# A change to a kernel

A Trainium2 kernel in raw Bass. Each change is traced through the code before it is run; then its result is given, and at the end why.

## The inputs

From the reference program:

~~~python
kernel_name = 'mk_recurrent_d2_jaxref_r8_05c400'
~~~

The reference program's inputs, by name, type and shape:

~~~text
L0_attn_X: float32 [4, 1024, 128]
L0_attn_W_qkv: float32 [128, 3072]
L0_attn_W_out: float32 [1024, 128]
L0_ffn_router_w: float32 [8, 128]
L0_ffn_w_fc: float32 [8, 512, 128]
L0_ffn_w_proj: float32 [8, 128, 512]
L0_ffn_shared_fc: float32 [512, 128]
L0_ffn_shared_proj: float32 [128, 512]
L1_attn_dt: float32 [64]
L1_attn_A: float32 [64]
L1_attn_Bmat: float32 [128, 64]
L1_attn_C: float32 [64, 128]
L1_attn_D: float32 [128]
L1_attn_norm_w: float32 [128]
L1_ffn_w_gate: float32 [352, 128]
L1_ffn_w_up: float32 [352, 128]
L1_ffn_w_down: float32 [128, 352]
~~~

## The kernel

This version passes the check below. Parts that the changes do not touch are left out, as marked.

~~~python
import concourse.bass as bass
from concourse import mybir
from contextlib import ExitStack
F32 = mybir.dt.float32
F32R = mybir.dt.float32r
U32 = mybir.dt.uint32
ALU = mybir.AluOpType
ACT = mybir.ActivationFunctionType
AX = mybir.AxisListType
B, T, D = 4, 1024, 128
NT = B * T
P = 128
TILES = NT // P
TPB = T // P
CH = 512
NCH = NT // CH
H, DH = 16, 64
PAIRS = H // 2
# ... lines 19 to 25 stand in the diff
IB = [(0, 128), (128, 128), (256, 96)]
# ... lines 27 to 29 left out
def attention_early(nc, ctx, g):
    sb, pb, sem = g.scope(ctx)
    g.qkv = sb("qkv_raw", [P, PAIRS, 3, 2 * DH], F32)
    g.wout = sb("wout_raw", [P, PAIRS, D], F32)
    g.w_hi = sb("w_hi", [P, 2, 2 * DH], F32R)
    g.w_lo = sb("w_lo", [P, 2, 2 * DH], F32R)
    g.wv_hi = sb("wv_hi", [P, PAIRS, 2 * DH], F32R)
    g.wv_lo = sb("wv_lo", [P, PAIRS, 2 * DH], F32R)
    g.wo = [sb(f"wo{i}", [P, D], F32) for i in range(2)]
# ... lines 39 to 44 stand in the diff
    g.V = [sb(f"V{p}", [P, TPB, 2 * DH], F32) for p in range(2)]
    g.attn_w_in = sem("attn_w_in")
# ... lines 47 to 50 left out
def rest_of_w_qkv(nc, g, src):
    nc.gpsimd.tensor_tensor(g.w_lo[:, :, :].rearrange("p c d -> p (c d)"), src,
                            g.w_hi[:, :, :].rearrange("p c d -> p (c d)").bitcast(F32), ALU.subtract).then_inc(g.wlo_staged, 1)
def layer0_norm_and_router(nc, ctx, g):
    sb, pb, sem = g.scope(ctx)
    x_tok = g.x_tok[:, :].rearrange("p (n d) -> p n d", d=D)
# ... lines 57 to 74 left out
    before = sb("before", [P, P], F32)
    ones = sb("ln_ones", [P, P], F32)
# ... lines 77 to 83 stand in the diff
    fills = sb("fills", [P, E], F32)
    ends = sb("ends", [P, E], F32)
# ... lines 86 to 93 left out
    ps_lg = [pb(f"ps_lg{i}", [P, TPB * E]) for i in range(2)]
    ps_n = [pb(f"ps_n{i}", [P, TILES * E]) for i in range(2)]
    x_in = [sem(f"x_in{b}") for b in range(B)]
    consts_in = sem("consts_in")
    zeros_done = sem("zeros_done")
    zeroed = sem("zeroed")
    mh_done = sem("mh_done")
    stats_done = sem("stats_done")
    var_done = sem("var_done")
    rstd_done = sem("rstd_done")
    xn_done = sem("xn_done")
    xt_ready = sem("xt_ready")
    hi_done = sem("hi_done")
    lo_done = sem("lo_done")
# ... lines 108 to 117 left out
    def cols(b):
        return slice(b * T, (b + 1) * T)
    with nc.Block() as block:
        @block.sync
        def _(sp):
            for b in range(B):
                sp.dma_start(x_tok[:, tiles(b), :], g.inp["X"][b].rearrange("(n p) d -> p n d", p=P)).then_inc(x_in[b], 16)
                if b == 0:
                    for dst, src in ((g.ident, "ident_d"), (rw_raw, "router_wT"), (iota8, "iota8_d"), (before, "before_d"),
                                     (tile_no, "tile_no_d"), (row_no, "row_no_d")):
                        sp.dma_start(dst[:, :], g.inp[src]).then_inc(consts_in, 16)
                    sp.dma_start(carry[:, :, :], g.inp["carry_d"]).then_inc(consts_in, 16)
# ... lines 130 to 135 stand in the diff
                sp.dma_start(rows[k], zeros[:, :]).then_inc(zeroed, 16)
            sp.wait_ge(zeroed, 64)
        @block.gpsimd
        def _(pool):
            nc.gpsimd.memset(mhalf[:, :], -0.5).then_inc(mh_done, 1)
            pool.wait_ge(mh_done, 1)
            for b in range(B):
                pool.wait_ge(var_done, b + 1)
                nc.gpsimd.tensor_tensor(rstd[:, b, :], var_eps[:, b, :], mhalf[:, :], ALU.pow).then_inc(rstd_done, 1)
                if b == 0:
                    nc.gpsimd.memset(ones[:, :], 1.0).then_inc(mh_done, 1)
                    nc.gpsimd.memset(zeros[:, :], 0.0).then_inc(zeros_done, 1)
            pool.wait_ge(rstd_done, B)
            pool.wait_ge(mh_done, 2)
            pool.wait_ge(zeros_done, 1)
            nc.gpsimd.memset(g.ones_r[:, :].bitcast(F32), 1.0).then_inc(g.preset, 1)
            nc.gpsimd.memset(g.mxw[:, :, :], 0.0).then_inc(g.preset, 1)
            nc.gpsimd.memset(g.V[1][:, TPB - 2:TPB, :], 0.0).then_inc(g.preset, 1)
            nc.gpsimd.memset(g.probs[:, :, :, :], 0.0).then_inc(g.preset, 1)
# ... lines 155 to 157 left out
            pool.sem_inc(g.add_done, ADD0 - 1)
# ... lines 159 to 162 left out
        def _(act):
# ... lines 164 to 170 stand in the diff
            nc.scalar.activation(g.w_hi[:, :, :], g.qkv[:, 0, 0:2, :], ACT.Copy).then_inc(g.w_staged, 1)
            act.wait_ge(gap_done, B)
            nc.scalar.activation(ratio[:, :], gap[:, :], ACT.Exp).then_inc(ratio_done, 1)
        @block.vector
        def _(v):
# ... lines 176 to 198 left out
            def low(b):
                v.wait_ge(hi_done, b + 1)
                nc.vector.tensor_tensor(g.xl[:, cols(b)], ps_t[b % 2][:, :], g.xh[:, cols(b)].bitcast(F32), ALU.subtract).then_inc(lo_done, 1)
# ... lines 202 to 271 left out
        def _(pe):
# ... lines 273 to 300 left out
            pe.wait_ge(picks_done, B)
# ... lines 302 to 305 left out
def expert_tiles(nc, ctx, g, routed):
    sb, pb, sem = g.scope(ctx)
# ... lines 308 to 338 stand in the diff
    ps_o = [pb(f"{tag}ps_o{i}", [P, CH]) for i in range(NO)]
# ... lines 340 to 349 stand in the diff
    hi_done = sem(tag + "hi_done")
    lo_done = sem(tag + "lo_done")
    down_done = sem(tag + "down_done")
    o_done = sem(tag + "o_done")
    y_ready = sem(tag + "y_ready")
# ... lines 355 to 366 stand in the diff
        gate_done = sem("gate_done")
    def is_int(i, value):
        return isinstance(i, int) and i == value
# ... lines 370 to 378 stand in the diff
        return near(i, q, NB)
    def turns(eng, body):
        body(0)
        if LAST > 1:
# ... lines 383 to 402 stand in the diff
                pe.wait_ge(x_in[s], i * 16 + 16)
# ... lines 404 to 419 stand in the diff
                    xh, xl = x_hi[s % NX][:, :], x_lo[s % NX][:, :]
# ... lines 421 to 427 left out
                nc.tensor.matmul(z, wl[:, w], xh, start=False, stop=True).then_inc(z_ready, 1)
# ... lines 429 to 440 stand in the diff
                nc.tensor.matmul(o, wh[:, w], h_hi[:, q % NH, :], start=j == 0, stop=False)
                nc.tensor.matmul(o, wl[:, w], h_hi[:, q % NH, :], start=False, stop=False)
                nc.tensor.matmul(o, wh[:, w], h_lo[:, q % NH, :], start=False, stop=j == FT - 1).then_inc(down_done, 1)
            def token_rows(i, s):
                pe.wait_ge(o_done, NO + i * NS + s + 1)
                pe.wait_ge(y_done, i * NS + s + 1)
# ... lines 447 to 454 stand in the diff
                        tokens(*tile(i, s + 1))
                    if blk(i, q - LAG):
# ... lines 457 to 489 stand in the diff
            def relu(i, q):
                act.wait_ge(z_ready, i * NB + q + 1)
                act.wait_ge(sq_done, i * NB + q + 1)
                nc.scalar.activation(r[:, q % NZ, :], ps_z[q % NZ][:, :], ACT.Relu).then_inc(relu_done, 1)
            def high(i, q):
                act.wait_ge(sq_done, NZ + i * NB + q + 1)
                act.wait_ge(down_done, i * NB + q + 1)
                nc.scalar.activation(h_hi[:, q % NH, :], r2[:, q % NH, :], ACT.Copy).then_inc(hi_done, 1)
            def result(i, s):
                act.wait_ge(down_done, NH + (i * NS + s + 1) * FT)
                if routed:
                    act.wait_ge(y_ready, i * NS + s + 1)
                    dst = oT[s % NO][:, :]
# ... lines 503 to 650 stand in the diff
    KT = T // P
# ... lines 652 to 657 stand in the diff
    P0 = 2
    PRESETS = 6
    HEADS = [slice(x * DH, (x + 1) * DH) for x in range(2)]
    qkv, wout, w_hi, w_lo, wv_hi, wv_lo, wo = g.qkv, g.wout, g.w_hi, g.w_lo, g.wv_hi, g.wv_lo, g.wo
    probs, psum_k, mask, ones, ones_r, mxw, V = g.probs, g.psum_k, g.mask, g.ones, g.ones_r, g.mxw, g.V
    w_in, preset, w_staged, wlo_staged, add_done = g.attn_w_in, g.preset, g.w_staged, g.wlo_staged, g.add_done
# ... lines 664 to 670 left out
    raw = sb("attn_raw", [P, CH], F32)
# ... lines 672 to 678 stand in the diff
    ps_v = pb("ps_v", [P, CH])
    ps_x = pb("ps_x", [P, CH])
# ... lines 681 to 693 left out
    picked = sem("picked")
# ... lines 695 to 700 stand in the diff
    LIST = [name for names in VISIT for name in names]
    FIRST = ["K0", "Q0", "K1", "V0", "V1", "Q1", "V2", "max0", "V3"]
    FIRST_MAX = {"Q0": range(0, 4), "K1": range(4, KT)}
    LAST = ["out0", "den1", "out1"]
# ... lines 705 to 737 left out
    with nc.Block() as block:
        @block.sync
# ... lines 740 to 745 stand in the diff
                n = i * 2
                sp.wait_ge(v_ready, n * 2 + 1)
                move(1)
# ... lines 749 to 756 stand in the diff
                names = FIRST if n is None else LAST if n is N else LIST
# ... lines 758 to 908 left out
        def _(act):
# ... lines 910 to 914 left out
            def read(n, name, par):
# ... lines 916 to 918 left out
                if name[0] in "KQ":
                    nc.scalar.activation((k_hi if name[0] == "K" else q_hi)[par][:, chunk(name)], ps_x[:, :], ACT.Copy).then_inc(hi_done, 1)
                elif name[0] == "V":
                    two = int(name[1]) + (0 if n is None else 2 - 2 * par)
                    rows = V_next[:, two * 2:two * 2 + 2, :].rearrange("p t d -> p (t d)")
                    if n is not None and two == 0:
                        act.wait_ge(v_moved[1], n // 2 * 16 + 16)
# ... lines 926 to 931 stand in the diff
            act.wait_ge(preset, PRESETS)
            nc.scalar.activation(warm[:, :], ones[:, 0:1], ACT.Exp)
            act.sem_inc(p_done, P0)
            for name in FIRST:
                read(None, name, 0)
                if name == "V2":
                    nc.scalar.activation(w_hi[:, :, :], qkv[:, 1, 0:2, :], ACT.Copy).then_inc(w_staged, 1)
            for n, par in pairs(act):
                for t in range(STEPS):
# ... lines 941 to 953 left out
                    if p == VISITS // 2:
                        act.wait_ge(attn_done, n * 2 + 2)
# ... lines 956 to 961 stand in the diff
            read(N, "den1", 0)
        @block.gpsimd
        def _(pool):
# ... lines 965 to 981 stand in the diff
# ... lines 982 to 995 left out
        def _(v):
# ... lines 997 to 1005 left out
            def low(n, name, par):
                hi, lo = (k_hi, k_lo) if name[0] == "K" else (q_hi, q_lo)
                v.wait_ge(hi_done, rounded(n, name))
                nc.vector.tensor_tensor(lo[par][:, chunk(name)], ps_x[:, :], hi[par][:, chunk(name)].bitcast(F32), ALU.subtract).then_inc(xv_done, 1)
            def shifts(n, name):
                hf = int(name[3])
                v.wait_ge(x_ready, nth(n, name))
                nc.vector.tensor_tensor(shift[hf][:, :].rearrange("p (j q) -> p j q", j=4),
                                        ps_x[:, 0:P].unsqueeze(1).to_broadcast([P, 4, P]),
                                        mask[:, :].unsqueeze(2).to_broadcast([P, 4, P]), ALU.mult).then_inc(shift_done, 1)
                v.wait_ge(shift_done, 1 if n is None else n * 2 + (2 if hf else 3))
                v.sem_inc(xv_done, 1)
            def inverse(n, hf, part):
                cols = slice(part * P, (part + 1) * P)
                v.wait_ge(xa_done, reads(n, f"den{hf}"))
# ... lines 1021 to 1026 stand in the diff
                v.wait_ge(raw_done, k)
                nc.vector.tensor_tensor(attn[:, :], raw[:, :], rden[:, :], ALU.mult).then_inc(attn_done, 1)
            def add_out(n, name):
                pair = (n + N - 1) % N
# ... lines 1031 to 1037 stand in the diff
                if name[0] in "KQ":
                    low(None, name, 0)
# ... lines 1040 to 1045 left out
            for n, par in pairs(v):
# ... lines 1047 to 1069 left out
                step(9)
# ... lines 1071 to 1076 stand in the diff
                step(13)
# ... lines 1078 to 1114 left out
def layer1(nc, ctx, g):
    sb, pb, sem = g.scope(ctx)
# ... lines 1117 to 1121 left out
    LAST = NCH - 1
# ... lines 1123 to 1172 left out
    ps_x = ps_a[:, 0:CH]
# ... lines 1174 to 1177 left out
    x_in = [sem(f"x1_in{b}") for b in range(B)]
    c_in = sem("l1_consts_in")
    w_in = sem("l1_weights_in")
# ... lines 1181 to 1194 left out
    y_ready = sem("y_ready")
    y_done = sem("y_done")
# ... lines 1197 to 1217 left out
    o_done = sem("o_done")
    stored = sem("stored")
    def rows(b):
        return slice(b * TPB, (b + 1) * TPB)
    def blocks(ap):
        return ap.rearrange("p (n k) -> p n k", k=BLK)
# ... lines 1224 to 1233 left out
    def first(c):
# ... lines 1235 to 1248 left out
    with nc.Block() as block:
# ... lines 1250 to 1266 left out
        def _(pool):
# ... lines 1268 to 1314 left out
            def body(c):
                n = streams_before(c)
                if not first(c):
                    pool.wait_ge(hT_ready, c)
                for i, end in enumerate((A_END, 2 * QS if no_input(c) else B_END)):
                    pool.wait_ge(q_step, steps_before(c) + end)
                    scaled(hq[:, i * HT:(i + 1) * HT, :].rearrange("p t (n k) -> p (t n) k", k=BLK), q_h[i],
                           n + i).then_inc(hq_done, 1)
                    if i == 0 and not last(c):
                        hidden(c + 1, 0)
                        hidden(c + 1, 1)
                if not no_input(c):
                    quantised_input(c + 3, steps_before(c) + X_END, n + 2)
            chunks(body)(pool)
        @block.scalar
        def _(act):
# ... lines 1331 to 1334 left out
            def weights():
                act.wait_ge(wT_ready, 1)
                for k in range(2):
                    nc.scalar.activation(wT_gu[:, k * INNER:(k + 1) * INNER], ps_c[:, k * CH:k * CH + INNER], ACT.Copy)
                for j, (lo, n) in enumerate(IB):
                    ins = nc.scalar.activation(wT_dn[0:n, j, :], ps_d[0:n, j * P:(j + 1) * P], ACT.Copy)
                ins.then_inc(wT_done, 1)
# ... lines 1342 to 1364 left out
            def gate(c):
                act.wait_ge(dn_ready, c + 1)
                if not first(c):
                    act.wait_ge(pr2_done, c)
                nc.scalar.activation(g1[:, :], ps_x, ACT.Silu).then_inc(g1_done, 1)
# ... lines 1370 to 1395 left out
            def body(c):
                if not first(c):
                    gate(c - 1)
                if not no_hidden(c):
                    input_T(c + 2)
                if first(c):
                    recurrence(0)
                if not no_result(c):
                    finish(c - 2)
                act.wait_ge(hT_ready, c + 1)
                for j, (lo, n) in enumerate(IB):
                    ins = nc.scalar.activation(hqT[0:n, j, :], ps_h[j][0:n, :], ACT.Copy)
                ins.then_inc(hT_done, 1)
                if not no_hidden(c):
                    gate_up(c + 2)
                if first(c):
                    recurrence(1)
# ... lines 1413 to 1417 left out
        def _(v):
# ... lines 1419 to 1436 left out
            def moments(b):
# ... lines 1438 to 1442 left out
                gate = g.gate[:, b * T:(b + 1) * T]
# ... lines 1444 to 1488 left out
            def body(c):
                hA, hB = ((h[:, bass.ds(c % 2, 1), i * HT:(i + 1) * HT, :].rearrange("p a t (n k) -> p (a t n) k", k=BLK),
                           *(a[:] for a in q_h[i])) for i in range(2))
                v.wait_ge(h_done, c * TC + HT)
                if not first(c):
                    v.wait_ge(hq_done, 2 * c - 1)
                quantise(nc, v, q_step, steps_before(c), [hA])
                if not no_result(c):
                    gated(c - 2)
                v.wait_ge(h_done, c * TC + TC)
                if not first(c):
                    v.wait_ge(hq_done, 2 * c)
                if no_input(c):
                    quantise(nc, v, q_step, steps_before(c) + QS, [hB])
                else:
                    v.wait_ge(xq_done, c + 3)
                    quantise(nc, v, q_step, steps_before(c) + QS, [hB, (input_rows(c + 3), *(a[:] for a in q_x))])
                if first(c):
                    states_of(1)
# ... lines 1508 to 1520 left out
        def _(pe):
# ... lines 1522 to 1528 left out
            def weights():
                pe.wait_ge(wq_done, 2)
                pe.wait_ge(ud_done, 1)
                for k in range(2):
                    for j, (lo, n) in enumerate(IB):
                        nc.tensor.transpose(ps_c[:, k * CH + lo:k * CH + lo + n], wq_gu[0:n, 3 * k + j, :], g.ident[0:n, 0:n])
                for j, (lo, n) in enumerate(IB):
                    ins = nc.tensor.transpose(ps_d[0:n, j * P:(j + 1) * P], wq_dn[:, lo:lo + n], g.ident[:, :])
                ins.then_inc(wT_ready, 1)
            def state_inputs(b):
# ... lines 1539 to 1550 left out
                for k in range(HALF):
                    cols = slice(k * CH, (k + 1) * CH)
# ... lines 1553 to 1567 left out
            def token_rows(c):
                pe.wait_ge(pr2_done, c + 1)
                for t in range(TC):
                    o = ps_o[:, t * P:(t + 1) * P]
                    nc.tensor.matmul(o, pr2[:, t * P:(t + 1) * P], g.ident[:, :], start=True, stop=False)
                    ins = nc.tensor.matmul(o, g.ident[:, :], x1[:, bass.ds(c * TC + t, 1), :].rearrange("p a d -> p (a d)"), start=False, stop=True)
                ins.then_inc(o_ready, 1)
# ... lines 1575 to 1597 left out
            def body(c):
# ... lines 1599 to 1633 left out
        def sb(name, shape, dt):
            return ctx.enter_context(nc.sbuf_tensor(name, shape, dt))
        def pb(name, shape):
            return ctx.enter_context(nc.psum_tensor(name, shape, F32))
        def sem(name):
            return ctx.enter_context(nc.semaphore(name))
        return sb, pb, sem
def program(nc, args, out):
# ... lines 1642 to 1649 stand in the diff
        g.x_tok = sb("x_tok", [P, NT], F32)
        g.gate = g.x_tok
# ... lines 1652 to 1671 left out
def layouts(np, a):
    c = np.ascontiguousarray
    def both(fc, proj):
        n = fc.shape[0]
        up = fc.transpose(0, 2, 1)
        dn = proj.transpose(0, 2, 1).reshape(n, FT, P, D).transpose(0, 2, 1, 3).reshape(n, P, FF)
        return c(np.concatenate([up, dn], axis=2).reshape(n * P, 2 * FF))
    wq = a["L0_attn_W_qkv"].reshape(D, PAIRS, 2 * DH, 3)
    carry = np.ones((P, E, TILES), np.float32)
    carry[:, :, 0] = 0.0
    mask = np.zeros((2, DH, 4), np.float32)
    for j in range(4):
        mask[:, j, j] = -1.0
    return {
# ... lines 1686 to 1694 left out
        "shared_d": both(a["L0_ffn_shared_fc"][None], a["L0_ffn_shared_proj"][None]),
# ... lines 1696 to 1701 stand in the diff
        "C_d": c(np.concatenate([a["L1_attn_C"]] * 2)),
# ... lines 1703 to 1721 left out
~~~

## The check

Each version is built for the chip and then run in the instruction-level simulator with its race detector on. The run must end, and the outputs must be finite and agree with the reference within bounds. A version can fail by a data race, a semaphore race, a deadlock, NaN or inf, wrong values, a read of memory that it has not written, or a refusal by the build. The simulator fills memory that was never written with NaN and refuses most reads of bytes that still belong to an earlier tile.

## Change 1, to the kernel above

~~~diff
--- before.py
+++ after.py
@@ -19,7 +19,8 @@
 RING = 8
 ADD0 = 8
 E, FF = 8, 512
-ROUTED = -(-(2 * NT // CH + E - 1) // 4) * 4
+ROUTED = 2 * NT // CH + E - 1
+ROW = D + 1
 FT = FF // P
 S = 64
 INNER = 352
@@ -39,6 +40,7 @@
     g.probs = sb("probs", [P, RING, 2, CH], F32)
     g.psum_k = [sb(f"psum_k{h}", [P, 2, CH], F32) for h in range(2)]
     g.mask = sb("mask", [P, 4], F32)
+    g.place = sb("place", [P, 2, TILES], U32)
     g.ones = sb("ones", [P, DH], F32)
     g.ones_r = sb("ones_r", [P, P], F32R)
     g.mxw = sb("mxw", [P, 2, DH], F32)
@@ -77,7 +79,7 @@
     carry = sb("carry", [P, E, TILES], F32)
     tile_no = sb("tile_no", [P, ROUTED], F32)
     row_no = sb("row_no", [P, 1], F32)
-    zeros = sb("zeros", [P, ROUTED * CH * D // P // 4], F32)
+    zeros = sb("zeros", [P, ROUTED * CH * ROW // P // 4], F32)
     in_tile = sb("in_tile", [P, E, TILES], F32)
     up_to = sb("up_to", [P, E, TILES], F32)
     count = sb("count", [P, E], U32)
@@ -130,6 +132,7 @@
             sp.dma_start(g.qkv[:, :, :, :], g.inp["qkv_d"]).then_inc(g.attn_w_in, 16)
             sp.dma_start(g.wout[:, :, :], g.inp["wout_d"]).then_inc(g.attn_w_in, 16)
             sp.dma_start(g.mask[:, :], g.inp["mask_d"]).then_inc(g.attn_w_in, 16)
+            sp.dma_start(g.place[:, :, :], g.inp["place_d"]).then_inc(g.attn_w_in, 16)
             sp.wait_ge(zeros_done, 1)
             rows = g.rows[:, :].rearrange("(k p n) d -> k p (n d)", k=4, p=P)
             for k in range(4):
@@ -164,7 +167,7 @@
             for b in range(B):
                 act.wait_ge(xt_ready, b + 1)
                 nc.scalar.activation(g.xh[:, cols(b)], ps_t[b % 2][:, :], ACT.Copy).then_inc(hi_done, 1)
-            act.wait_ge(g.attn_w_in, 48)
+            act.wait_ge(g.attn_w_in, 64)
             nc.scalar.activation(g.wo[0][:, :], g.wout[:, 0, :], ACT.Copy)
             nc.scalar.activation(g.wo[1][:, :], g.wout[:, 1, :], ACT.Copy)
             nc.scalar.activation(g.wv_hi[:, :, :], g.qkv[:, :, 2, :], ACT.Copy)
@@ -308,31 +311,37 @@
     tag = "r_" if routed else "s_"
     NTI = ROUTED if routed else NCH
     NS = 4
-    NI = NTI // NS
+    NI = -(-NTI // NS)
     NB = NS * FT
     LAST = NI - 1
+    NTL = NTI - LAST * NS
+    NBL = NTL * FT
     LAG = 5
     SPLIT = 2
     NZ = 4
     NH = 8
     NO = 2
-    NW = 2 if routed else 1
+    NW = NS if routed else 1
     NX = 2
     r = sb(tag + "relu", [P, NZ, CH], F32)
     r2 = sb(tag + "relu2", [P, NH, CH], F32)
     h_hi = sb(tag + "h_hi", [P, NH, CH], F32R)
     h_lo = sb(tag + "h_lo", [P, NH, CH], F32R)
-    w_raw = [sb(f"{tag}w_raw{s}", [P, 2 * FF], F32) for s in range(NS if routed else 1)]
-    w_hi = [sb(f"{tag}w_hi{s}", [P, 2 * FF], F32R) for s in range(NW)]
-    w_lo = [sb(f"{tag}w_lo{s}", [P, 2 * FF], F32R) for s in range(NW)]
     if routed:
+        w = [sb(f"{tag}w{s}", [P, 4 * FF], F32R) for s in range(NS)]
+        w_hi = [t[:, 0:2 * FF] for t in w]
+        w_lo = [t[:, 2 * FF:4 * FF] for t in w]
         w_row = [sb(f"{tag}w_row{s}", [P, 1], U32) for s in range(NS)]
-        x_raw = [sb(f"{tag}x_raw{s}", [P, CH // P, D], F32) for s in range(NS)]
+        x_raw = [sb(f"{tag}x_raw{s}", [P, CH // P, ROW], F32) for s in range(NS)]
         x_hi = [sb(f"{tag}x_hi{s}", [P, CH], F32R) for s in range(NX)]
         x_lo = [sb(f"{tag}x_lo{s}", [P, CH], F32R) for s in range(NX)]
         oT = [sb(f"{tag}oT{s}", [P, CH], F32) for s in range(NO)]
         y_row = [sb(f"{tag}y_row{s}", [P, CH // P, D], F32) for s in range(NS)]
+        y_at = [sb(f"{tag}y_at{s}", [P, CH // P, 1], U32) for s in range(NS)]
     else:
+        w_raw = sb("s_w_raw", [P, 2 * FF], F32)
+        w_hi = [sb("s_w_hi", [P, 2 * FF], F32R)]
+        w_lo = [sb("s_w_lo", [P, 2 * FF], F32R)]
         oT_all = sb("s_oT", [P, NT], F32)
         y = [sb(f"y{k}", [P, TILES, D], F32) for k in range(2)]
     ps_z = [pb(f"{tag}ps_z{i}", [P, CH]) for i in range(NZ)]
@@ -340,10 +349,6 @@
     ps_2 = pb(tag + "ps_2", [P, 2 * CH])
     ps_x, ps_y = ps_2[:, 0:CH], ps_2[:, CH:2 * CH]
     w_in = [sem(f"{tag}w_in{s}") for s in range(NS if routed else 1)]
-    uphi_done = sem(tag + "uphi_done")
-    dnhi_done = sem(tag + "dnhi_done")
-    uplo_done = sem(tag + "uplo_done")
-    dnlo_done = sem(tag + "dnlo_done")
     z_ready = sem(tag + "z_ready")
     relu_done = sem(tag + "relu_done")
     sq_done = sem(tag + "sq_done")
@@ -355,12 +360,18 @@
     if routed:
         x_in = [sem(f"x_in{s}") for s in range(NS)]
         row_done = sem("row_done")
+        at_done = sem("at_done")
+        places_begun = sem("places_begun")
+        store_begun = sem("store_begun")
+        weights_begun = sem("weights_begun")
         xt_ready = sem("xt_ready")
         xhi_done = sem("xhi_done")
         xlo_done = sem("xlo_done")
         y_done = sem("y_done")
         y_out = [sem(f"y_out{s}") for s in range(NS)]
     else:
+        whi_done = sem("s_whi_done")
+        wlo_done = sem("s_wlo_done")
         y_in = [[sem(f"y_in{b}{k}") for k in range(2)] for b in range(B)]
         sum_step = sem("sum_step")
         sum_done = sem("sum_done")
@@ -370,9 +381,11 @@
     def near(i, k, n):
         if k < 0:
             return None if is_int(i, 0) else (i - 1, k + n)
-        if k >= n:
-            return None if is_int(i, LAST) else (i + 1, k - n)
-        return i, k
+        if is_int(i, LAST):
+            return (i, k) if k < n * NTL // NS else None
+        return (i, k) if k < n else (i + 1, k - n)
+    def blocks(i):
+        return range(NBL if is_int(i, LAST) else NB)
     def tile(i, s):
         return near(i, s, NS)
     def blk(i, q):
@@ -383,20 +396,33 @@
             with eng.Fori(1, LAST) as i:
                 body(i)
         body(LAST)
+    def batch_at(i, s):
+        t = i * NS + s
+        return t // 2 - 2 if t % 2 == 0 and t >= 4 else None
     with nc.Block() as block:
         @block.sync
         def _(sp):
             if not routed:
-                sp.dma_start(w_raw[0][:, :], g.inp["shared_d"]).then_inc(w_in[0], 16)
+                sp.dma_start(w_raw[:, :], g.inp["shared_d"]).then_inc(w_in[0], 16)
+                for b in range(B):
+                    for k in range(2):
+                        first = 1 + k * NT + b * T
+                        sp.dma_start(y[k][:, b * TPB:(b + 1) * TPB, :],
+                                     g.results[first:first + T, :].rearrange("(n p) d -> p n d", p=P)).then_inc(y_in[b][k], 16)
                 return
             def load(i, s):
                 sp.dma_start(x_raw[s][:, :, :], g.rows[bass.ds((i * NS + s) * CH, CH), :].rearrange("(n p) d -> p n d", p=P)).then_inc(x_in[s], 16)
+            def reload(i, s):
+                sp.wait_ge(xt_ready, (i - 1) * NS + s + 1)
+                sp.wait_ge(at_done, (i - 1) * NS + s + 1)
+                load(i, s)
             for s in range(NS):
                 load(0, s)
-            with sp.Fori(1, NI) as i:
+            with sp.Fori(1, LAST) as i:
                 for s in range(NS):
-                    sp.wait_ge(xt_ready, (i - 1) * NS + s + 1)
-                    load(i, s)
+                    reload(i, s)
+            for s in range(NTL):
+                reload(LAST, s)
         @block.tensor
         def _(pe):
             def tokens(i, s):
@@ -404,16 +430,16 @@
                 if not (is_int(i, 0) and s == 0):
                     pe.wait_ge(xlo_done, i * NS + s)
                 for t in range(CH // P):
-                    ins = nc.tensor.transpose(ps_x[:, t * P:(t + 1) * P], x_raw[s][:, t, :], g.ident[:, :])
+                    ins = nc.tensor.transpose(ps_x[:, t * P:(t + 1) * P], x_raw[s][:, t, 0:D], g.ident[:, :])
                 ins.then_inc(xt_ready, 1)
             def up(i, q):
                 s, j = divmod(q, FT)
                 if j == 0:
                     if routed:
                         pe.wait_ge(xlo_done, i * NS + s + 1)
-                        pe.wait_ge(uplo_done, i * NS + s + 1)
+                        pe.wait_ge(w_in[s], i * 16 + 16)
                     elif is_int(i, 0) and s == 0:
-                        pe.wait_ge(uplo_done, 1)
+                        pe.wait_ge(wlo_done, 1)
                 pe.wait_ge(relu_done, i * NB + q + 1)
                 w = slice(j * P, (j + 1) * P)
                 if routed:
@@ -429,12 +455,8 @@
             def down(i, q):
                 s, j = divmod(q, FT)
                 if j == 0:
-                    if routed:
-                        pe.wait_ge(dnlo_done, i * NS + s + 1)
-                    elif is_int(i, 0) and s == 0:
-                        pe.wait_ge(dnlo_done, 1)
                     pe.wait_ge(o_done, i * NS + s + 1)
-                pe.wait_ge(lo_done, NH + i * NB + q + 1)
+                pe.wait_ge(lo_done, i * NB + q + 1)
                 w = slice(FF + j * P, FF + (j + 1) * P)
                 wh, wl = w_hi[s % NW], w_lo[s % NW]
                 o = ps_o[s % NO][:, :]
@@ -447,8 +469,15 @@
                 for t in range(CH // P):
                     ins = nc.tensor.transpose(ps_y[:, t * P:(t + 1) * P], oT[s % NO][:, t * P:(t + 1) * P], g.ident[:, :])
                 ins.then_inc(y_ready, 1)
+            def shared_rows(b):
+                pe.wait_ge(o_done, NO + 2 * b + 2)
+                if b:
+                    pe.wait_ge(sum_step, b)
+                for t in range(TPB):
+                    ins = nc.tensor.transpose(ps_2[:, t * P:(t + 1) * P], oT_all[:, b * T + t * P:b * T + (t + 1) * P], g.ident[:, :])
+                ins.then_inc(y_ready, 1)
             def body(i):
-                for q in range(NB):
+                for q in blocks(i):
                     s, j = divmod(q, FT)
                     up(i, q)
                     if routed and j == 0 and tile(i, s + 1):
@@ -457,33 +486,23 @@
                         down(*blk(i, q - LAG))
                     if routed and j == 0 and tile(i, s - 3):
                         token_rows(*tile(i, s - 3))
+                    if not routed and j == 0 and batch_at(i, s) is not None:
+                        shared_rows(batch_at(i, s))
             pe.sem_inc(down_done, NH)
             pe.sem_inc(y_ready, NO)
             if routed:
                 tokens(0, 0)
             turns(pe, body)
-            for q in range(NB - LAG, NB):
+            for q in range(NBL - LAG, NBL):
                 down(LAST, q)
             if routed:
-                for s in range(NS - 3, NS):
+                for s in range(NTL - 3, NTL):
                     token_rows(LAST, s)
                 return
-            for b in range(B):
-                pe.wait_ge(o_done, NO + 2 * b + 2)
-                if b:
-                    pe.wait_ge(sum_step, b)
-                for t in range(TPB):
-                    ins = nc.tensor.transpose(ps_2[:, t * P:(t + 1) * P], oT_all[:, b * T + t * P:b * T + (t + 1) * P], g.ident[:, :])
-                ins.then_inc(y_ready, 1)
+            for b in range(2, B):
+                shared_rows(b)
         @block.scalar
         def _(act):
-            def weights(i, s, part):
-                cols = slice(part * FF, (part + 1) * FF)
-                if part == 0:
-                    act.wait_ge(w_in[s], i * 16 + 16)
-                elif not (is_int(i, 0) and s < NW):
-                    act.wait_ge(down_done, NH + (i * NS + s - NW + 1) * FT)
-                nc.scalar.activation(w_hi[s % NW][:, cols], w_raw[s][:, cols], ACT.Copy).then_inc((uphi_done, dnhi_done)[part], 1)
             def tokens(i, s):
                 act.wait_ge(xt_ready, i * NS + s + 1)
                 nc.scalar.activation(x_hi[s % NX][:, :], ps_x, ACT.Copy).then_inc(xhi_done, 1)
@@ -503,148 +522,138 @@
                 else:
                     dst = oT_all[:, bass.ds((i * NS + s) * CH, CH)]
                 nc.scalar.activation(dst, ps_o[s % NO][:, :], ACT.Copy).then_inc(o_done, 1)
-            def store(i, s):
-                act.wait_ge(y_done, i * NS + s + 2)
-                act.dma_start(g.results[bass.ds((i * NS + s) * CH, CH), :].rearrange("(n p) d -> p n d", p=P), y_row[s][:, :, :]).then_inc(y_out[s], 16)
+            def token_rows(i, s):
+                act.wait_ge(y_ready, NO + i * NS + s + 1)
+                if not is_int(i, 0):
+                    act.wait_ge(y_out[s], i * 64)
+                nc.scalar.activation(y_row[s][:, :, :].rearrange("p t d -> p (t d)"), ps_y, ACT.Copy).then_inc(y_done, 1)
+            def gate(b):
+                act.wait_ge(sum_done, b + 1)
+                rows = g.gate[:, b * TPB * D:(b + 1) * TPB * D]
+                nc.scalar.activation(rows, rows, ACT.Silu).then_inc(gate_done, 1)
             def body(i):
-                for q in range(NB):
+                for q in blocks(i):
                     s, j = divmod(q, FT)
                     relu(i, q)
                     if blk(i, q - SPLIT):
                         high(*blk(i, q - SPLIT))
                     if routed and j == 0 and tile(i, s + 1):
                         tokens(*tile(i, s + 1))
-                    if routed and j == 1 and tile(i, s + 1):
-                        weights(*tile(i, s + 1), 0)
-                    if routed and j == 2:
-                        if not (is_int(i, 0) and s == 0):
-                            weights(i, s, 1)
-                        if tile(i, s - 3):
-                            store(*tile(i, s - 3))
+                    if routed and j == 1 and tile(i, s - 3):
+                        token_rows(*tile(i, s - 3))
                     if j == 3 and tile(i, s - 2):
                         result(*tile(i, s - 2))
             act.sem_inc(relu_done, NZ)
             act.sem_inc(o_done, NO)
             if routed:
+                act.sem_inc(y_done, 1)
                 tokens(0, 0)
-            weights(0, 0, 0)
-            weights(0, 0, 1)
+            else:
+                act.wait_ge(w_in[0], 16)
+                nc.scalar.activation(w_hi[0][:, :], w_raw[:, :], ACT.Copy).then_inc(whi_done, 1)
             turns(act, body)
-            for q in range(NB - SPLIT, NB):
+            for q in range(NBL - SPLIT, NBL):
                 high(LAST, q)
-            for s in range(NS - 2, NS):
+            for s in range(NTL - 2, NTL):
                 result(LAST, s)
             if routed:
-                for s in range(NS - 3, NS):
-                    store(LAST, s)
-                for s in range(NS):
-                    act.wait_ge(y_out[s], 16 * NI)
+                for s in range(NTL - 3, NTL):
+                    token_rows(LAST, s)
                 return
             for b in range(B):
-                act.wait_ge(sum_done, b + 1)
-                rows = g.gate[:, b * TPB * D:(b + 1) * TPB * D]
-                nc.scalar.activation(rows, rows, ACT.Silu).then_inc(gate_done, 1)
+                gate(b)
         @block.gpsimd
         def _(pool):
             if not routed:
-                for b in range(B):
-                    for k in range(2):
-                        for t in range(b * TPB, (b + 1) * TPB):
-                            nc.gpsimd.indirect_dma_start(y[k][:, t, :], None, g.results[:, :],
-                                                         bass.IndirectOffsetOnAxis(ap=g.pos[:, k, t:t + 1], axis=0)).then_inc(y_in[b][k], 16)
                 return
             def weight_rows(i, s):
                 if not is_int(i, 0):
-                    pool.wait_ge(dnlo_done, (i - 1) * NS + s + 1)
+                    pool.wait_ge(down_done, NH + ((i - 1) * NS + s + 1) * FT)
                 nc.gpsimd.tensor_copy(w_row[s][:, :], g.tile_w[:, bass.ds(i * NS + s, 1)]).then_inc(row_done, 1)
             def weights(s):
-                nc.gpsimd.indirect_dma_start(w_raw[s][:, :], None, g.inp["experts_d"],
+                nc.gpsimd.indirect_dma_start(w[s][:, :].bitcast(F32), None, g.w_split[:, :],
                                              bass.IndirectOffsetOnAxis(ap=w_row[s][:, 0:1], axis=0)).then_inc(w_in[s], 16)
-            def body(i):
-                for q in range(NB):
-                    s, j = divmod(q, FT)
+            def places(i, s):
+                pool.wait_ge(x_in[s], i * 16 + 16)
+                if not is_int(i, 0):
+                    pool.wait_ge(y_out[s], i * 64)
+                pool.sem_inc(places_begun, 1)
+                nc.gpsimd.tensor_copy(y_at[s][:, :, :], x_raw[s][:, :, D:ROW].bitcast(U32)).then_inc(at_done, 1)
+            def store(i, s):
+                pool.wait_ge(at_done, i * NS + s + 1)
+                pool.wait_ge(y_done, i * NS + s + 2)
+                pool.sem_inc(store_begun, 1)
+                for t in range(CH // P):
+                    nc.gpsimd.indirect_dma_start(g.results[:, :], bass.IndirectOffsetOnAxis(ap=y_at[s][:, t, 0:1], axis=0),
+                                                 y_row[s][:, t, :], None).then_inc(y_out[s], 16)
+            def turn(i):
+                for s in range(NTL if is_int(i, LAST) else NS):
                     ahead = tile(i, s + NS - 1)
-                    if j == 2 and ahead:
+                    if ahead:
+                        weight_rows(*ahead)
                         pool.wait_ge(row_done, ahead[0] * NS + ahead[1] + 1)
-                    pool.wait_ge(relu_done, NZ + i * NB + q + 1)
-                    pool.wait_ge(lo_done, i * NB + q + 1)
-                    nc.gpsimd.tensor_tensor(r2[:, q % NH, :], r[:, q % NZ, :], r[:, q % NZ, :], ALU.mult).then_inc(sq_done, 1)
-                    if j == 1 and ahead:
-                        weight_rows(*ahead)
-                    if j == 2 and ahead:
+                        pool.sem_inc(weights_begun, 1)
                         weights(ahead[1])
-            pool.sem_inc(sq_done, NZ)
+                    if tile(i, s - 3):
+                        store(*tile(i, s - 3))
+                    places(i, s)
             for s in range(NS - 1):
                 weight_rows(0, s)
             pool.wait_ge(row_done, NS - 1)
             for s in range(NS - 1):
                 weights(s)
-            turns(pool, body)
+            turns(pool, turn)
+            for s in range(NTL - 3, NTL):
+                store(LAST, s)
+            for s in range(NS):
+                pool.wait_ge(y_out[s], 64 * (NI if s < NTL else LAST))
         @block.vector
         def _(v):
-            def rest(i, s, part):
-                cols = slice(part * FF, (part + 1) * FF)
-                v.wait_ge((uphi_done, dnhi_done)[part], i * NS + s + 1)
-                nc.vector.tensor_tensor(w_lo[s % NW][:, cols], w_raw[s][:, cols], w_hi[s % NW][:, cols].bitcast(F32),
-                                        ALU.subtract).then_inc((uplo_done, dnlo_done)[part], 1)
             def tokens(i, s):
                 v.wait_ge(xhi_done, i * NS + s + 1)
                 nc.vector.tensor_tensor(x_lo[s % NX][:, :], ps_x, x_hi[s % NX][:, :].bitcast(F32), ALU.subtract).then_inc(xlo_done, 1)
             def square(i, q):
                 v.wait_ge(relu_done, NZ + i * NB + q + 1)
-                v.wait_ge(lo_done, i * NB + q + 1)
                 nc.vector.tensor_tensor(r2[:, q % NH, :], r[:, q % NZ, :], r[:, q % NZ, :], ALU.mult).then_inc(sq_done, 1)
             def low(i, q):
                 v.wait_ge(hi_done, i * NB + q + 1)
                 nc.vector.tensor_tensor(h_lo[:, q % NH, :], r2[:, q % NH, :], h_hi[:, q % NH, :].bitcast(F32), ALU.subtract).then_inc(lo_done, 1)
-            def token_rows(i, s):
-                v.wait_ge(y_ready, NO + i * NS + s + 1)
-                if not is_int(i, 0):
-                    v.wait_ge(y_out[s], i * 16)
-                nc.vector.tensor_copy(y_row[s][:, :, :].rearrange("p t d -> p (t d)"), ps_y).then_inc(y_done, 1)
-            def body(i):
-                for q in range(NB):
-                    s, j = divmod(q, FT)
-                    if not routed:
-                        square(i, q)
-                    if blk(i, q - SPLIT):
-                        low(*blk(i, q - SPLIT))
-                    if not routed:
-                        continue
-                    if j == 0 and tile(i, s + 1):
-                        tokens(*tile(i, s + 1))
-                    if j == 1 and tile(i, s + 1):
-                        rest(*tile(i, s + 1), 0)
-                    if j == 1 and tile(i, s - 3):
-                        token_rows(*tile(i, s - 3))
-                    if j == 2 and not (is_int(i, 0) and s == 0):
-                        rest(i, s, 1)
-            v.sem_inc(lo_done, NH)
-            if routed:
-                v.sem_inc(y_done, 1)
-                tokens(0, 0)
-            else:
-                v.sem_inc(sq_done, NZ)
-            rest(0, 0, 0)
-            rest(0, 0, 1)
-            turns(v, body)
-            for q in range(NB - SPLIT, NB):
-                low(LAST, q)
-            if routed:
-                for s in range(NS - 3, NS):
-                    token_rows(LAST, s)
-                return
             gate = g.gate[:, :].rearrange("p (t d) -> p t d", d=D)
-            for b in range(B):
+            def weighted(b):
                 v.wait_ge(y_ready, NO + b + 1)
                 for k in range(2):
-                    v.wait_ge(y_in[b][k], TPB * 16)
+                    v.wait_ge(y_in[b][k], 16)
                     for t in range(b * TPB, (b + 1) * TPB):
                         other = ps_2[:, t % TPB * P:(t % TPB + 1) * P] if k == 0 else gate[:, t, :]
                         ins = nc.vector.scalar_tensor_tensor(gate[:, t, :], y[k][:, t, :], g.weight[:, k, t:t + 1], other, ALU.mult, ALU.add)
                     ins.then_inc((sum_step, sum_done)[k], 1)
                     if k == 0:
                         v.wait_ge(sum_step, b + 1)
+            def body(i):
+                for q in blocks(i):
+                    s, j = divmod(q, FT)
+                    square(i, q)
+                    if blk(i, q - SPLIT):
+                        low(*blk(i, q - SPLIT))
+                    if not routed:
+                        if j == 0 and batch_at(i, s) is not None:
+                            weighted(batch_at(i, s))
+                        continue
+                    if j == 0 and tile(i, s + 1):
+                        tokens(*tile(i, s + 1))
+            v.sem_inc(sq_done, NZ)
+            if routed:
+                tokens(0, 0)
+            else:
+                v.wait_ge(whi_done, 1)
+                nc.vector.tensor_tensor(w_lo[0][:, :], w_raw[:, :], w_hi[0][:, :].bitcast(F32), ALU.subtract).then_inc(wlo_done, 1)
+            turns(v, body)
+            for q in range(NBL - SPLIT, NBL):
+                low(LAST, q)
+            if routed:
+                return
+            for b in range(2, B):
+                weighted(b)
 def layer0_attention(nc, ctx, g):
     sb, pb, sem = g.scope(ctx)
     N = B * PAIRS
@@ -652,6 +661,8 @@
     STEPS = 2 * KT
     VISITS = STEPS // 2
     SCALE = DH ** -0.5
+    QW = 2 * FF * E // N
+    QUARTERS = 2 * FF // QW
     EARLY = 3
     PARTS = 4
     ADDS = KT - 1
@@ -672,7 +683,10 @@
     attn = sb("attn", [P, CH], F32)
     mxh = sb("mxh", [P, 2, 4, 2], F32)
     warm = sb("warm", [P, 1], F32)
-    x_rows = sb("x_rows", [P, D], F32)
+    x_rows = sb("x_rows", [P, 2, ROW], F32)
+    we = sb("we_raw", [P, QW], F32)
+    we_hi = sb("we_hi", [P, QW], F32R)
+    we_lo = sb("we_lo", [P, QW], F32R)
     at_rows = sb("at_rows", [P, 2, 1], U32)
     ps_s = [pb(f"ps_s{i}", [P, 2, CH]) for i in range(2)]
     ps_m = pb("ps_m", [P, 2, CH])
@@ -695,6 +709,10 @@
     scattered = sem("scattered")
     attn_done = sem("attn_done")
     xs_in = sem("xs_in")
+    we_in = sem("we_in")
+    we_hi_done = sem("we_hi_done")
+    we_lo_done = sem("we_lo_done")
+    we_out = sem("we_out")
     v_moved = [sem(f"v_moved{p}") for p in range(2)]
     VISIT = [("out0", "K0"), ("den1", "Q0"), ("max1", "V0"), ("K1",), ("out1",), ("den0", "Q1"), ("max0", "V1"), ()]
     LATE = ("K1", "out1")
@@ -740,6 +758,14 @@
         def _(sp):
             def move(p):
                 sp.dma_start(V[p][:, :, :], V_next[:, :, p * 2 * DH:(p + 1) * 2 * DH]).then_inc(v_moved[p], 16)
+            def expert_part(n):
+                rows, col = bass.ds(n // QUARTERS * P, P), n % QUARTERS * QW
+                sp.wait_ge(we_lo_done, n + 1)
+                sp.dma_start(g.w_split[rows, bass.ds(col, QW)], we_hi[:, :].bitcast(F32)).then_inc(we_out, 16)
+                sp.dma_start(g.w_split[rows, bass.ds(col + 2 * FF, QW)], we_lo[:, :].bitcast(F32)).then_inc(we_out, 16)
+            def load_part(n):
+                sp.dma_start(we[:, :], g.inp["experts_d"][bass.ds(n // QUARTERS * P, P), bass.ds(n % QUARTERS * QW, QW)]).then_inc(we_in, 16)
+            load_part(0)
             sp.wait_ge(xa_done, AHEAD["a"])
             move(0)
             with sp.Fori(0, N // 2) as i:
@@ -749,8 +775,15 @@
                 batch = bass.ds((n + 2) // PAIRS % B * T, T)
                 sp.dma_start(xs_hi[:, :].bitcast(F32), g.xh[:, batch].bitcast(F32)).then_inc(xs_in, 16)
                 sp.dma_start(xs_lo[:, :].bitcast(F32), g.xl[:, batch].bitcast(F32)).then_inc(xs_in, 16)
+                expert_part(n)
+                load_part(n + 1)
+                expert_part(n + 1)
+                load_part((n + 2) % N)
                 sp.wait_ge(xa_done, reads(n + 1, "V1"))
                 move(0)
+            sp.wait_ge(we_in, (N + 1) * 16)
+            sp.wait_ge(we_out, N * 32)
+            sp.wait_ge(v_moved[0], (N // 2 + 1) * 16)
         @block.tensor
         def _(pe):
             def bank_free(n, name):
@@ -926,6 +959,11 @@
                     nc.scalar.activation(rows, ps_x[:, :], ACT.Copy).then_inc(xa_done, 1)
                 else:
                     nc.scalar.activation(den[:, :], ps_x[:, :], ACT.Copy).then_inc(xa_done, 1)
+            def expert_part(n):
+                act.wait_ge(we_in, n * 16 + 16)
+                if not (isinstance(n, int) and n == 0):
+                    act.wait_ge(we_out, n * 32)
+                nc.scalar.activation(we_hi[:, :], we[:, :], ACT.Copy).then_inc(we_hi_done, 1)
             def keep_values(k):
                 act.wait_ge(v_ready, k)
                 nc.scalar.activation(raw[:, :], ps_v[:, :], ACT.Copy).then_inc(raw_done, 1)
@@ -956,6 +994,8 @@
                         keep_values(n * 2 + 2)
                     for name in VISIT[p][1:]:
                         read(n, name, 1 - par)
+                    if p == VISITS // 2:
+                        expert_part(n)
                     if p == VISITS - 1:
                         stage(n, par)
             keep_values(N * 2 + 1)
@@ -965,17 +1005,18 @@
             pool.wait_ge(w_staged, 2)
             rest_of_w_qkv(nc, g, qkv[:, 1, 0:2, :].rearrange("p c d -> p (c d)"))
             def pick(n):
-                nc.gpsimd.tensor_copy(x_rows[:, :], g.x_tok[:, bass.ds(n * D, D)]).then_inc(picked, 1)
+                nc.gpsimd.tensor_copy(x_rows[:, :, 0:D], g.x_tok[:, bass.ds(n * D, D)].unsqueeze(1).to_broadcast([P, 2, D])).then_inc(picked, 1)
+                nc.gpsimd.tensor_copy(x_rows[:, :, D:ROW].bitcast(U32), g.place[:, :, bass.ds(n, 1)]).then_inc(picked, 1)
                 nc.gpsimd.tensor_copy(at_rows[:, :, :], g.pos[:, :, bass.ds(n, 1)]).then_inc(picked, 1)
             def scatter(k):
                 nc.gpsimd.indirect_dma_start(g.rows[:, :], bass.IndirectOffsetOnAxis(ap=at_rows[:, k, 0:1], axis=0),
-                                             x_rows[:, :], None).then_inc(scattered, 16)
+                                             x_rows[:, k, :], None).then_inc(scattered, 16)
             pick(0)
             for n, par in pairs(pool):
                 for t in range(STEPS):
                     hf, kt = divmod(t, KT)
                     if t == 1:
-                        pool.wait_ge(picked, n * 2 + 2)
+                        pool.wait_ge(picked, n * 3 + 3)
                     if kt == 1:
                         pool.wait_ge(x_ready, nth(n, "den1") if hf else nth(n, "den0") - len(LIST))
                     if kt:
@@ -1021,6 +1062,9 @@
                 ins = nc.vector.reciprocal(rden[:, cols], den[:, cols])
                 if part == PARTS - 1:
                     ins.then_inc(rden_done, 1)
+            def expert_part(n):
+                v.wait_ge(we_hi_done, n + 1)
+                nc.vector.tensor_tensor(we_lo[:, :], we[:, :], we_hi[:, :].bitcast(F32), ALU.subtract).then_inc(we_lo_done, 1)
             def normalise(n, hf):
                 k = n * 2 + (1 if hf else 2)
                 v.wait_ge(rden_done, k)
@@ -1031,7 +1075,7 @@
                 v.wait_ge(x_ready, nth(n, name))
                 tok = bass.ds(pair // PAIRS * T + int(name[3]) * CH, CH)
                 nc.vector.tensor_tensor(g.sT[:, tok], ps_x[:, :], g.sT[:, tok], ALU.add).then_inc(xv_done, 1)
-            v.wait_ge(w_in, 48)
+            v.wait_ge(w_in, 64)
             v.wait_ge(preset, PRESETS)
             nc.vector.memset(attn[:, :], 0.0).then_inc(attn_done, 1)
             for name in FIRST:
@@ -1071,6 +1115,7 @@
                 add_out(n, "out1")
                 step(10)
                 step(11)
+                expert_part(n)
                 inverse(n, 0, 0)
                 step(12)
                 low(n, "Q1", nxt)
@@ -1642,8 +1687,9 @@
     g = Shared(nc)
     g.inp = args
     g.out = out
-    g.rows = nc.dram_tensor("rows", (ROUTED * CH, D), F32, kind="Internal").ap()
-    g.results = nc.dram_tensor("results", (ROUTED * CH, D), F32, kind="Internal").ap()
+    g.rows = nc.dram_tensor("rows", (ROUTED * CH, ROW), F32, kind="Internal").ap()
+    g.w_split = nc.dram_tensor("w_split", (E * P, 4 * FF), F32, kind="Internal").ap()
+    g.results = nc.dram_tensor("results", (1 + 2 * NT, D), F32, kind="Internal").ap()
     with ExitStack() as ctx:
         sb, pb, sem = g.scope(ctx)
         g.ident = sb("ident", [P, P], F32)
@@ -1696,6 +1742,7 @@
         "qkv_d": c(wq.transpose(0, 1, 3, 2)),
         "wout_d": c(a["L0_attn_W_out"].reshape(PAIRS, P, D).transpose(1, 0, 2)),
         "mask_d": c(mask.reshape(P, 4)),
+        "place_d": c(1 + np.arange(2 * NT, dtype=np.uint32).reshape(2, TILES, P).transpose(2, 0, 1)),
         "dt_d": c(np.tile(a["L1_attn_dt"], 2).reshape(P, 1)),
         "A_d": c(np.tile(a["L1_attn_A"], 2).reshape(P, 1)),
         "Bmat_d": c(a["L1_attn_Bmat"]),
~~~

### Trace

1. Hunks in order.
 - Constants: `ROUTED` 24→23, `ROW`=129; new `g.place` [P,2,32] U32; `zeros` resized; `place_d` is a fourth group on `attn_w_in`, waits 48→64.
 - `expert_tiles`: `NI`, `NTL`, `NBL`, `NW`; one `w` tensor per slot holding hi and lo halves; `x_raw` 129 wide; `y_at`; weight-split semaphores dropped for routed; new `at_done` and three `*_begun`.
 - `near`, `blocks`, `batch_at`; sp loads; PE waits; `shared_rows` moved into the loop.
 - Act takes `token_rows`; Pool takes scattered stores; Vector takes `square`.
 - Attention: `we*` buffers, `expert_part`, `x_rows` [P,2,129], `picked` n*3+3, closing sp waits.
 - DRAM: `rows` 129 wide, `w_split` (1024,2048), `results` (8193,128); `place_d`.

2. Is 23 tiles enough? The sum of ceil(n_e/512) over 8 experts with 8192 rows is at most floor((8192+8·511)/512)=23. `zeros` is 23·512·129/128/4=2967 columns; `(k p n) d` gives n=23 and 23·129=2967. It matches, and a never-filled row has place 0.

3. Last turn. Routed: NI=6, LAST=5, NTL=3, NBL=12. `near` at LAST admits tile k<3 and block k<16·3//4=12. From i=4, `tile(i, s+3)` with s=3 is (5,2), which exists; at LAST, s=0 gives 3, hence None. Downs: the body reaches q-5=6, the tail covers 7 to 11. Results: the body ends with (5,0), the tail does 1 and 2. Token rows: the body does (4,1..3), the tail 0..2. Shared: NTI=8, NI=2, NTL=4, no Fori. Every tile appears once.

4. Sp loads. `reload(i,s)` waits `xt_ready` and `at_done` at (i-1)*4+s+1, so both readers of `x_raw[s]` (PE columns 0:D, Pool column D) are finished. Slot 3 gets loads for i=0..4, slots 0..2 for i=0..5. No later load can fill a pending `x_in[s]` wait.

5. Weights. `weight_rows(i,s)` waits `down_done` ≥ 8+((i-1)*4+s+1)*4; with the initial `NH`=8 that is the last down matmul of the slot's previous tile. The ups precede it; the Trainium skill's TensorE page says MATMULs complete in program order. PE `up` waits `w_in[s]` ≥ i*16+16 and Pool waits the full `row_done`. `down` needs no separate weight wait since both halves arrive in one gather. Closed for the `w` bytes.

6. `square` lost its `lo_done` wait: is `r2[q%8]` still being read by `high` or `low` of q-8? PE issues `down(q-6)` before `up(q)`, and that down waited `lo_done` ≥ q-5, so low(q-8) and, through `hi_done`, high(q-8) are complete. Then z_ready → relu → `relu_done` → square(q). For q=8: up(8) follows down(2), which waited lo_done 3. The `NH` preset left both `lo_done` and its PE wait. Nothing is lost. `r[q%4]` is guarded by relu's `sq_done` wait, with `v.sem_inc(sq_done, NZ)` now on Vector for both cases.

7. Stores. For tile T, `y_done` starts at 1; the act copy raises it to T+2, the value `store` waits. PE's `y_done` ≥ T+1 frees `ps_y`. `y_out[s]` gains 64 per tile, and act waits i*64 before rewriting `y_row[s]`, Pool before rewriting `y_at[s]`. Four DMAs share a semaphore but only the full sum is awaited, and the next four come after the act wait. Final: 384 for slots 0..2, 320 for slot 3, as issued.

8. Can Pool's order deadlock? At turn T it waits for down(T-1), which PE reaches at block 4T+8, under tile T+2. Before that PE needs weights T+1 and T+2, issued in turns T-2 and T-1. x for T+3 is reloaded after places(T-1), also before. Weights T+3 and x T+4 are needed only at tile T+3. Act's `token_rows(T)` at block 4(T+3)+1 waits for the store of T-4, issued in turn T-1. At the end, result(22) wants `y_ready` 23 = 2+21 token rows, and PE's token_rows(20) wants y_done 21, given by tile 19 in the body. No cycle.

9. Row addresses. `place_d[p,k,t]`=1+k*4096+t*128+p; `pick` puts it bitwise in column 128 of `x_rows`, U32 to U32, at most 8192, exact even through fp32. Shared reads start at `1 + k * NT + b * T`, in `(n p)` order. All 8192 rows are written once; row 0 is never read.

10. Row 0 takes all padding rows, 11776-8192=3584 of them, from DMAs in flight together. The skill's DMA page says a repeated index in one scatter keeps one writer, and nothing orders DMAs across engines. The values never reach an output. Whether the race detector resolves indirect addresses down to that row cannot be read here; the two earlier scatters of one token tile into `g.rows` were also left unordered, but their rows were unique. It stays as a risk.

11. `expert_part` in attention. QW=256, QUARTERS=4; n=31 gives rows 896..1023, columns 768..1023, lo at 1792..2047: `w_split` is fully written. `we` is reloaded after `we_lo_done` n+1, which implies both reads. `we_hi` is rewritten after `we_out` ≥ n*32; `we_lo` follows via `we_hi_done`. Loads number 1+32=33, and (N+1)*16=528 agrees; `we_out` 1024; `v_moved[0]` 17 moves. Sp's expert_part(n+1) needs act's middle visit of n+1, whose load was issued just before. The printed order shows no cycle.

12. `pick`: three increments, wait 3n+3. Shapes [P,2,128] and [P,2,1] match. `place` is complete through act's wait of 64 before `w_staged`, and by the block end.

13. Shared. shared_rows(0) at block 16 waits `o_done` 4; result(1) is act's block 15. b=1 at block 24 needs result(3) from block 23 and `sum_step` 1 from Vector's block 16. `y_in` receives one DMA of 16 each. Engines agree on order.

14. Space. Expert weights are 32768 B per partition before and after; attention grows by about 3.6 KiB, with the total not formable.

15. No certain fault appears. The riskiest new access is the concurrent scatter to row 0; no read touches it because loads begin at `1 + k * NT`. The riskiest reuse, `r2`, closes with `pe.wait_ge(lo_done, i * NB + q + 1)`. The forecast is a pass, with a reported DRAM race as the main alternative.

Verdict before the run: it passes the check (chance of passing: 75 in 100).

### Result

The version failed with a data race.

~~~text
RaceCondition: Single-core race (core 0)
WRITE(results) without proper synchronization with prior op WRITE(results) that updates y_out0 to 144, but this WRITE only waited on y_out0 >= 128. Both are SDMA packets (numbered per (queue, engine) ring, over the whole run, in the order their producers registered them): prior is packets on SWDGE queue 0 (qPoolDynamic) engines 0,1,2,3,4,5,6,7,8,9,10,11,12,13,14,15 (#111 on engine 0); current is packets on SWDGE queue 0 (qPoolDynamic) engines 0,1,2,3,4,5,6,7,8,9,10,11,12,13,14,15 (#112 on engine 0): the two DMAs spray these bytes over their engines differently (or the simulator does not know w [cut]
Prior Instruction I-4243 :  PL DMACopy out=[dt.float32@results_set:[[128, 8193], [1, 128]]] in=[dt.float32@r_y_row0_set:[[512, 128], [1, 128]], dt.uint32@r_y_at0_set:[[4, 128], [1, 1]], R[Pool_last_index_4241]] queue=qPoolDynamic mode=Copy oob_is_err=True cce_op=AluOpType.bypass single_packet=False ant_dge_precooked=False  update:S[y_out0]+=16
Current Instruction I-4246 :  PL DMACopy out=[dt.float32@results_set:[[128, 8193], [1, 128]]] in=[dt.float32@r_y_row0_set+128:[[512, 128], [1, 128]], dt.uint32@r_y_at0_set+1:[[4, 128], [1, 1]], R[Pool_last_index_4244]] queue=qPoolDynamic mode=Copy oob_is_err=True cce_op=AluOpType.bypass single_packet=False ant_dge_precooked=False  update:S[y_out0]+=16
~~~

## Trying a fix

Step 10 named this risk. Prior I-4243 (`y_out0` to 144) and current I-4246 (`y_out0` >= 128) are DMAs t=0 and t=1 of `store(2, 0)`, packets #111 and #112. Each DMA needs its predecessor's full increment, across tiles too, so the wait belongs inside `store`'s loop.

~~~diff
--- before.py
+++ after.py
@@ -587,4 +587,5 @@
                     nc.gpsimd.indirect_dma_start(g.results[:, :], bass.IndirectOffsetOnAxis(ap=y_at[s][:, t, 0:1], axis=0),
                                                  y_row[s][:, t, :], None).then_inc(y_out[s], 16)
+                    pool.wait_ge(y_out[s], i * 64 + (t + 1) * 16)
             def turn(i):
                 for s in range(NTL if is_int(i, LAST) else NS):
~~~

Four DMAs still add 64 per tile, and the waits 16, 32, 48 and 64 above `i * 64` order every scatter after the one before it, including the next slot's. The DMA needs nothing later from Pool, so no cycle arises. Repeated row 0 inside one DMA remains, in a row that is never read. The main risk is a second fault in the parts that had not yet run, the later turns and the shared expert. Chance of passing: 77 in 100.

The patched version passed the check.

The run confirms that order between the scatters removes the race; the patched version was not run on a chip. "Each DMA needs its predecessor's full increment" is too wide: only scatters that share row 0 do. The patch also orders scatters of real rows and gives up their overlap within and across tiles. A separate target in `results` for each padding row, set through its place column, would keep it.

## Why change 1 failed

Two scatters from Pool to the same bytes need a wait or an explicit drain between them, even on one queue; the message shows such a pair, and the Trainium skill's DMA page agrees that the queue does not order the DMAs. Before the change, `store` sent one direct DMA per tile to that tile's own `CH` rows, so no two stores met.

On a chip row 0 is never read, because loads begin at `1 + k * NT`. Only the checker objects.

The trace in hindsight. Step 10 found the place but left it open, because whether the detector resolves indirect addresses "cannot be read here".

The count in the same step was enough to make the collision certain: 3584 padding rows fall in at least 28 DMAs of 128, more than the 23 tiles, so some tile has two with no wait between them. The patched version still sends all padding to row 0 and passes, so order alone was missing.

Step 10 also leaned on the two scatters of one token tile into `g.rows` being unordered. `scatter` is printed, but its call sites are not.

Step 15 used "no read touches it" to close a write against a write. That argument settles harm to the output, not the race, and its "No certain fault appears" was therefore false. Step 7 counted the `y_out` sums correctly, but did not ask whether the four DMAs under one sum write disjoint rows.

Step 8 misplaced one block, with no bearing on this fault. The last down of tile T-1 is block 4T-1, and with `LAG = 5` PE issues it at block 4T+4, under tile T+1, not at 4T+8 under tile T+2. It comes earlier than the step assumed, so its finding of no cycle is not weakened.

To carry over. When a scatter is given a dump row for padding, count how many unordered DMAs can name that row. Two unordered writes to a target that no one reads are still a race for this checker, so any two scatters that may name the same row need a wait or an explicit drain between them, or must be given different rows.
